# A change to a kernel

A Trainium2 kernel in raw Bass for eight cores. Each change is traced through the code before it is run; then its result is given, and at the end why.

## The reference

~~~python
import numpy as np
import jax
import jax.numpy as jnp
def _softmax(x, axis=-1):
    return jax.nn.softmax(x, axis=axis)
def _gelu(x):
    return jax.nn.gelu(x, approximate=True)
def _silu(x):
    return jax.nn.silu(x)
def _sigmoid(x):
    return jax.nn.sigmoid(x)
def _layernorm(x, axis=-1, eps=1e-5):
    m = jnp.mean(x, axis=axis, keepdims=True)
    v = jnp.var(x, axis=axis, keepdims=True)
    return (x - m) / jnp.sqrt(v + eps)
def _scatter_add(tgt, idx, src, axis=0):
    return tgt.at[idx].add(src)
def _segment_sum(src, seg, n):
    return jax.ops.segment_sum(src, seg, n)
kernel_name = 'mk_sandwich_d1_jaxref_1024_01be95'
def setup_inputs(seed: int = 0):
    np.random.seed(seed)
    _w = jnp.asarray
    def _L0_attn_setup():
        import jax, jax.numpy as jnp
        import numpy as np
        key = jax.random.key(seed)
        k1, k2, k3 = jax.random.split(key, 3)
        N, S, D = (8, 2048, 1024)
        x = jax.random.normal(k1, (N, S, D), dtype=jnp.float32)
        std = np.sqrt(2.0 / D).astype(np.float32)
        w_lhs = jax.random.normal(k2, (1, 1, D), dtype=jnp.float32) * std
        w_rhs = jax.random.normal(k3, (1, 1, D), dtype=jnp.float32) * std
        return {'x': x, 'w_lhs': w_lhs, 'w_rhs': w_rhs}
    _L0_attn_in = _L0_attn_setup()
    def _L0_ffn_setup():
        import jax, jax.numpy as jnp
        import numpy as np
        N_EXPERTS = 8
        TOP_K = 2
        D_MODEL = 1024
        HIDDEN = 4096
        ROUTED_H = 1024
        BATCH, SEQ = (2, 4096)
        key = jax.random.key(seed)
        ks = jax.random.split(key, 8)
        std = 0.02
        return {'x': jax.random.normal(ks[0], (BATCH, SEQ, D_MODEL), dtype=jnp.float32), 'w12': std * jax.random.normal(ks[1], (N_EXPERTS, 2 * ROUTED_H, D_MODEL), dtype=jnp.float32), 'w3': std * jax.random.normal(ks[2], (N_EXPERTS, D_MODEL, ROUTED_H), dtype=jnp.float32), 'shared_w1': std * jax.random.normal(ks[3], (HIDDEN, D_MODEL), dtype=jnp.float32), 'shared_w2': std * jax.random.normal(ks[4], (HIDDEN, D_MODEL), dtype=jnp.float32), 'shared_w3': std * jax.random.normal(ks[5], (D_MODEL, HIDDEN), dtype=jnp.float32), 'router_w': std * jax.random.normal(ks[6], (N_EXPERTS, D_MODEL), dtype=jnp.float32), 'expert_bias': jnp.zeros((N_EXPERTS,), dtype=jnp.float32)}
    _L0_ffn_in = _L0_ffn_setup()
    _d = {
        "L0_attn_x": _L0_attn_in["x"],
        "L0_attn_w_lhs": _L0_attn_in["w_lhs"],
        "L0_attn_w_rhs": _L0_attn_in["w_rhs"],
        "L0_ffn_w12": _L0_ffn_in["w12"],
        "L0_ffn_w3": _L0_ffn_in["w3"],
        "L0_ffn_shared_w1": _L0_ffn_in["shared_w1"],
        "L0_ffn_shared_w2": _L0_ffn_in["shared_w2"],
        "L0_ffn_shared_w3": _L0_ffn_in["shared_w3"],
        "L0_ffn_router_w": _L0_ffn_in["router_w"],
        "L0_ffn_expert_bias": _L0_ffn_in["expert_bias"],
    }
    _x0 = _d["L0_attn_x"]
    _d["L0_attn_x"] = jax.random.normal(jax.random.fold_in(jax.random.key(seed), 1), (8, 2048, 1024), dtype=_x0.dtype)
    del _x0
    return _d
def reference(L0_attn_x, L0_attn_w_lhs, L0_attn_w_rhs, L0_ffn_w12, L0_ffn_w3, L0_ffn_shared_w1, L0_ffn_shared_w2, L0_ffn_shared_w3, L0_ffn_router_w, L0_ffn_expert_bias):
    def _L0_attn_ref(x, w_lhs, w_rhs):
        import jax, jax.numpy as jnp
        import numpy as np
        lhs = x * w_lhs
        rhs = x * w_rhs
        scores = jnp.einsum('nsd,ntd->nst', lhs, rhs)
        attn = jax.nn.softmax(scores, axis=2)
        return jnp.einsum('nst,ntd->nsd', attn, x)
    def _L0_ffn_ref(x, w12, w3, shared_w1, shared_w2, shared_w3, router_w, expert_bias):
        import jax, jax.numpy as jnp
        import numpy as np
        N_EXPERTS = 8
        TOP_K = 2
        D_MODEL = 1024
        HIDDEN = 4096
        ROUTED_H = 1024
        BATCH, SEQ = (2, 4096)
        b, s, d = x.shape
        xf = x.reshape(-1, d)
        shared = jax.nn.silu(xf @ shared_w1.T) * (xf @ shared_w2.T) @ shared_w3.T
        scores = jax.nn.sigmoid(xf @ router_w.T)
        _, top_idx = jax.lax.top_k(scores + expert_bias, TOP_K)
        mask = jax.nn.one_hot(top_idx, N_EXPERTS, dtype=xf.dtype).sum(axis=-2)
        gates = scores * mask
        h12 = jnp.einsum('td,ehd->teh', xf, w12)
        h1, h2 = jnp.split(h12, 2, axis=-1)
        h = jax.nn.silu(h1) * h2 * gates[:, :, None]
        routed = jnp.einsum('teh,edh->td', h, w3)
        return (shared + routed).reshape(b, s, d)
    x = L0_attn_x
    x = x + _layernorm(_L0_attn_ref(_layernorm(x, axis=-1), L0_attn_w_lhs, L0_attn_w_rhs), axis=-1)
    x = x + _layernorm(_L0_ffn_ref(_layernorm(x, axis=-1), L0_ffn_w12, L0_ffn_w3, L0_ffn_shared_w1, L0_ffn_shared_w2, L0_ffn_shared_w3, L0_ffn_router_w, L0_ffn_expert_bias), axis=-1)
    return x
~~~

## The kernel

This version passes the check below. Parts that the changes do not touch are left out, as marked.

~~~python
import numpy as np
import concourse.bass as bass
import concourse.mybir as mybir
from concourse.bass_utils import run_bass_kernel_spmd
F32 = mybir.dt.float32
BF16 = mybir.dt.bfloat16
I32 = mybir.dt.int32
U32 = mybir.dt.uint32
AX = mybir.AxisListType.X
ALU = mybir.AluOpType
ACT = mybir.ActivationFunctionType
P = 128
D = 1024
NCD = D // P
H_SH = 4096
NEXP = 8
RH = 1024
EPS = 1e-5
# ... lines 19 to 27 stand in the diff
NR = 4
NCST = 2 * NR * NEXP + NB + NEXP
def _act_table_idx(nc, set_name):
    from concourse.hw_specs import get_activation_tables
    for idx, name in enumerate(get_activation_tables(nc.m.arch).keys()):
        if name == set_name:
            return idx
    raise KeyError(set_name)
def build_program():
# ... lines 37 to 56 stand in the diff
        fb = int(np.prod(shape[1:])) * mybir.dt.size(dtype)
        assert 0 <= off and off + fb <= ARENA_B, (name, off)
        return nc.alloc_sbuf_tensor_at(name, shape, dtype, offset=SB_BASE + off)
    a_fm = sb_at("afm", [P, NCD, T], BF16, 0)
    n1_fm = sb_at("n1fm", [P, NCD, T], BF16, 32 * KB)
    n1_tm = [sb_at(f"n1tm{i}", [P, D], BF16, (68 + 2 * i) * KB) for i in range(NT)]
    P_T = [sb_at(f"pt{b}", [P, NT, QB], BF16, (100 + 16 * b) * KB) for b in range(NQB)]
# ... lines 64 to 77 stand in the diff
    s_w12 = [[s_all[b][n - 2][:, 0:2 * n, :].rearrange("p (n k) (c q) -> p n k c q", k=2, q=P)
              for n in (2, 3)] for b in range(2)]
    s_w3 = [[s_all[b][n - 2][:, 2 * n:3 * n, :] for n in (2, 3)] for b in range(2)]
    e_all = [sb_at(f"eall_{h}", [P, 12, KB], BF16, e_off[h]) for h in range(2)]
# ... lines 82 to 100 stand in the diff
        fb = int(np.prod(shape[1:])) * mybir.dt.size(dtype)
        pp += (fb + 63) // 64 * 64
        return t
    wlv = sb_seq("wlv", [P, NCD], F32)
    wrv = sb_seq("wrv", [P, NCD], F32)
    wprod = sb_seq("wprod", [P, NCD], F32)
    tinyv = sb_seq("tinyv", [P, 1], F32)
# ... lines 108 to 115 stand in the diff
    ltri = sb_seq("ltri", [P, P], BF16)
    rwt_sb = sb_seq("rwt", [P, NCD, NEXP], BF16)
    RC = NR * NEXP
    csts = sb_seq("csts", [P, NCST], F32)
    biasr, iotaE, thr, base0 = (csts[:, 0:RC], csts[:, RC:2 * RC], csts[:, 2 * RC:2 * RC + NB],
                                csts[:, 2 * RC + NB:NCST])
    sc, vsc, mx8, ixf, E1, E2, tmp, prod = (
        sb_seq(n, [P, RC], F32) for n in ("sc", "vsc", "mx8", "ixf", "E1", "E2", "tmp", "prod"))
    ix8 = sb_seq("ix8", [P, RC], U32)
    M = sb_seq("M", [P, RC], BF16)
    base, cnt8, nb8, inc8, st8, one8, delta = (
        sb_seq(n, [P, NEXP], F32) for n in ("base", "cnt8", "nb8", "inc8", "st8", "one8", "delta"))
    slot = [sb_seq(f"slot{k}", [P, NT], F32) for k in range(2)]
# ... lines 129 to 135 stand in the diff
    shift = sb_seq("shift", [P, NT], F32)
    mvy, mv2 = (sb_seq(n, [P, 2 * NT], F32) for n in ("mvy", "mv2"))
    vey, ry, d2y, ve2, r2, nm2, den = (
# ... lines 139 to 145 stand in the diff
        def alloc(self, name, shape, dtype=F32):
            g = nc.psum_tensor(name, shape, dtype)
            h = g.__enter__()
            self.gs.append(g)
# ... lines 150 to 164 left out
    tp2 = phC.alloc("tp2", [P, NCD, P], BF16)
    phC.close()
    phD = Ps()
    hp = [[phD.alloc(f"h{k}p{b}", [P, 512], F32) for k in (1, 2)] for b in "ab"]
    ob = [phD.alloc(f"ob{i}", [P, 512], F32) for i in range(4)]
# ... lines 170 to 177 left out
    def mksem(name):
        g = nc.semaphore(name)
        h = g.__enter__()
        sem_guards.append(g)
# ... lines 182 to 188 stand in the diff
    names += [f"sct{i}" for i in range(len(n2tm))]
    S = {n: mksem(n) for n in names}
    cnt = {n: 0 for n in names}
    _sem_name = {id(S[n]): n for n in names}
    def inc(s, n=1):
        cnt[_sem_name[id(s)]] += n
        return cnt[_sem_name[id(s)]]
    def cur(s):
        return cnt[_sem_name[id(s)]]
    ops = {"sync": [], "gpsimd": [], "tensor": [], "scalar": [], "vector": []}
    def E(eng, fn, drain=False):
        ops[eng].append((fn, drain))
    def W(eng, s, v):
        E(eng, lambda e, s=s, v=v: e.wait_ge(s, v))
    def dma(eng, out_ap, in_ap, s):
        v = inc(s, 16)
        E(eng, lambda e, o=out_ap, i=in_ap, ss=s: e.dma_start(out=o, in_=i).then_inc(ss, 16))
# ... lines 206 to 220 left out
    def wt(eng, tok):
        if tok is None:
            return
        if tok[0] == "dec":
            E(eng, lambda e: e.wait_ge(S[tok[1]], tok[2]).then_inc(S[tok[1]], -tok[2]))
        elif tok[0] == "peek":
            W(eng, S[tok[1]], tok[2])
        elif waited.get((eng, tok[0]), 0) < tok[1]:
            waited[(eng, tok[0])] = tok[1]
            W(eng, S[tok[0]], tok[1])
    def put(eng, fn, sem, drain=False):
        v = inc(S[sem])
        E(eng, lambda e: fn(e).then_inc(S[sem], 1), drain)
        return (sem, v)
    def give(eng, fn, sem):
        E(eng, lambda e: fn(e).then_inc(S[sem], 1))
    def credit(eng, sem, n=1):
        E(eng, lambda e: e.sem_inc(S[sem], n))
    def mm(out, lhsT, rhs, start, stop):
# ... lines 240 to 253 stand in the diff
                we_d[2 * k + h, :, 4 * q * KB:(4 * q + 4) * KB].rearrange("p (a b) -> p a b", b=KB),
# ... lines 255 to 260 stand in the diff
    x_free, x_tok = {}, {}
    def x_load(n, buf):
        wt("sync", x_free.get(buf))
        x_tok[n] = load("sync", x_r[buf][:], x_tiled[n % NT], f"xl{buf}")
# ... lines 265 to 273 left out
    for t_, o_ in ((idnb[:], cst_d[:, P:2 * P]), (onesb[:], cst_d[:, 0:P]), (ltri[:], cst_d[:, 2 * P:3 * P]),
                   (rwt_sb[:].rearrange("p c e -> p (c e)"), rwt_d[:, :])):
# ... lines 276 to 282 stand in the diff
    wt("tensor", cg_tok)
    def moments(src, i, mv_):
        b = i % 2
        V(lambda e: e.bn_stats(bns[b][:, 0:6], src[:, 0:512]), False)
        V(lambda e: e.bn_stats(bns[b][:, 6:12], src[:, 512:1024]))
        V(lambda e: e.bn_aggr(mv_[:, 2 * i:2 * i + 2], bns[b][:]))
# ... lines 289 to 339 left out
    def ln1_bound(i):
# ... lines 341 to 353 left out
        row = lnb[blk % 2]
        brow_free[blk] = put("scalar", lambda e: e.activation(
            row[:], brow[blk % 2][:], ACT.Ln, bias=tinyv[0:1, :]), "act", drain=True)
# ... lines 357 to 380 left out
    for s in range(NT + 3):
# ... lines 382 to 397 left out
        for _ in range(2):
            if ready:
                scores(*ready.pop(0))
        if s == NT - 1:
# ... lines 402 to 408 stand in the diff
    for g in ready:
        scores(*g)
        exps()
    z_done = ("s_z", cur(S["s_z"]))
# ... lines 413 to 439 left out
    def y2(g):
# ... lines 441 to 451 left out
        t = put("vector", lambda e: e.tensor_scalar(
            ve2[:, s], mv2[:, 2 * g + 1:2 * g + 2], float(EPS), None, ALU.add), "dve")
        r2_tok[g] = rsqrt(g, r2, ve2, t)
        wt("sync", y_free[g])
        x2_tok[g] = load("sync", x2s_tiled[g], x2t[o][:], f"x2{o}")
        if g + 4 < NT:
            x_load(NT + g + 4, g % 4)
    def n2a(g):
        o = g % 2
        s = slice(g, g + 1)
        wt("vector", r2_tok[g])
# ... lines 463 to 480 stand in the diff
                E("tensor", f)
        wt("vector", tp2_tok[g])
        n2_tok[g] = put("vector", lambda e: e.tensor_copy(n2_t[:, :, tile(g)], tp2[:]), "dve")
    def logits(g):
        wt("tensor", n2_tok[g])
        wt("tensor", pos_free.get(g // NR - 1))
        for c in range(NCD):
            f = mm(logit[:, (g % NR) * NEXP:(g % NR + 1) * NEXP], n2_fm[c][:, tile(g)], rwt_sb[:, c, :], c == 0, c == NCD - 1)
            if c == NCD - 1:
# ... lines 490 to 496 stand in the diff
    def over(t, n):
        return t[:].rearrange("p (o e) -> p o e", o=1).to_broadcast([P, n, NEXP])
    def route_a(q):
        wt("scalar", logit_tok[NR * q + NR - 1])
        wt("scalar", idx_tok.get(q - 1))
        t = put("scalar", lambda e: e.activation(sc[:], logit[:, 0:RC], ACT.Sigmoid), "act")
        wt("vector", t)
        wt("vector", c_tok)
        V(lambda e: e.tensor_add(vsc[:], sc[:], biasr))
        for i in range(NR):
            s = slice(i * NEXP, (i + 1) * NEXP)
            E("vector", lambda e, s=s: e.max(mx8[:, s], vsc[:, s]), i == NR - 1)
        for i in range(NR):
            s = slice(i * NEXP, (i + 1) * NEXP)
            E("vector", lambda e, s=s: e.max_index(ix8[:, s], mx8[:, s], vsc[:, s]), i == NR - 1)
        V(lambda e: e.tensor_copy(ixf[:], ix8[:]))
        for k, Ek in enumerate((E1, E2)):
            best = e3(ixf)[:, :, k:k + 1]
# ... lines 515 to 522 stand in the diff
            f = mm(logit[:, RPOS + (i + 1) * NEXP:RPOS + (NR + 1) * NEXP].rearrange("p (i e) -> p i e", e=NEXP),
                   onesb[:], M[:, i * NEXP:(i + 1) * NEXP].rearrange("p (o e) -> p o e", o=1).to_broadcast([P, n, NEXP]),
                   False, i == NR - 1)
            if i == NR - 1:
# ... lines 527 to 537 stand in the diff
        V(lambda e: e.tensor_tensor(
            e3(tmp), logit[:, RPOS:RPOS + RC].rearrange("p (i e) -> p i e", e=NEXP), over(base, NR), ALU.add))
        pos_free[q] = put("vector", lambda e: e.tensor_add(
            base[:], base[:], logit[:, RPOS + RC:RPOS + RC + NEXP]), "dve")
        for k, Ek in enumerate((E1, E2)):
            V(lambda e, Ek=Ek: e.tensor_mul(prod[:], Ek[:], tmp[:]))
# ... lines 544 to 550 stand in the diff
        for k in range(2):
# ... lines 552 to 563 stand in the diff
    for g in range(NT):
        av(g)
# ... lines 566 to 573 stand in the diff
        q, s = divmod(g - 6, NR)
# ... lines 575 to 592 stand in the diff
    pair_free = [y_free[NT - 2], y_free[NT - 1]]
    bank_free = [None] * 4
    grp = [0]
    bank_i = [0]
    banks = [0, 1]
# ... lines 598 to 613 stand in the diff
        w = s_w12[sl][n - 2]
# ... lines 615 to 621 stand in the diff
                    E("tensor", f)
            if k == 0:
# ... lines 624 to 627 left out
                ta = put("scalar", lambda e: e.activation(sg[pr][:], hp[pr][0][:], ACT.Silu), "act")
# ... lines 629 to 631 left out
                if mid is not None:
# ... lines 633 to 636 left out
        tv = put("vector", lambda e: e.tensor_mul(SG[b][j][:], sg[pr][:], hp[pr][1][:]), "dve")
        pair_free[pr] = tv
        last_p1[0] = toks[1]
        if hooks:
# ... lines 641 to 650 stand in the diff
            for h in range(2):
# ... lines 652 to 661 stand in the diff
                wt("vector", t)
# ... lines 663 to 672 stand in the diff
        return t
    regs = {}
    for eng, et in (("tensor", nc.tensor), ("scalar", nc.scalar), ("vector", nc.vector), ("sync", nc.sync)):
        regs[eng] = [nc.alloc_register(et.engine, f"{n}_{eng}") for n in ("blo", "bhi")]
# ... lines 677 to 681 left out
    def loop(eng, body):
# ... lines 683 to 688 left out
        def f(e):
            with e.If_lt(lo, hi):
                with e.Fori(lo, hi) as i:
                    i.min_val, i.max_val = 0, 38
                    reg["i"] = i
                    for fn, dr in inner:
                        fn(e)
                        if dr:
                            e.drain()
# ... lines 698 to 721 left out
    def e_S2():
        wt("tensor", ("dec", "cr_gt", 1))
        wt("tensor", ("dec", "cr_of", 1))
        for h in range(2):
            for j in range(NCD):
                f = mm(ob[h][:], GT[:, j, :], e_w3[j // 4][:, j % 4, h * 512:(h + 1) * 512],
                       j == 0, j == NCD - 1)
                if j == NCD - 1:
                    give("tensor", f, "cr_o")
                else:
                    E("tensor", f)
    def act_h(half):
        wt("scalar", ("dec", f"cr_h1{'ab'[half]}", 1))
        give("scalar", lambda e: e.activation(sg[half][:], hp[half][0][:], ACT.Silu), f"cr_s{'ab'[half]}")
    def act_out():
        wt("scalar", ("dec", "cr_o", 1))
        wt("scalar", ("dec", "cr_ys", 16))
# ... lines 739 to 755 stand in the diff
        for eng in ("tensor", "scalar", "vector"):
            load_regs(eng, gs_i[0:1, k:k + 1], ge_i[0:1, k:k + 1])
            E(eng, lambda e, eng=eng: e.reg_add(regs[eng][0], regs[eng][0], 1))
        wt("tensor", e_loaded[(k, 0)])
        wt("tensor", ("dec", "cr_xT", 1))
        wt("tensor", pair_free[0])
# ... lines 762 to 768 stand in the diff
        wt("tensor", pair_free[1])
# ... lines 770 to 776 stand in the diff
        for b in (BT, 0, 1):
            wt("tensor", bank_free[b])
# ... lines 779 to 789 left out
        def act_turn(i):
            act_h(0)
            act_h(1)
# ... lines 793 to 800 stand in the diff
        loop("vector", dve_turn)
        pair_free[0], pair_free[1] = ("dec", "cr_ha", 1), None
        bank_free[0], bank_free[1] = ("dec", "cr_of", 1), None
        bank_free[BT], bank_free[BX] = None, ("peek", "cr_xT", 1)
# ... lines 805 to 814 left out
    def r_last():
# ... lines 816 to 819 left out
    def r_blocks():
        bank_free[BT] = pos_free[NT // NR - 1]
        bank_free[BX] = n2_tok[NT - 1]
        V(lambda e: e.drain(), False)
# ... lines 824 to 834 left out
        V(lambda e: e.tensor_copy(ge_i[:], inc8[:]))
        state["tab"] = put("vector", lambda e: e.tensor_copy(gs_i[:], st8[:]), "dve", drain=True)
    def r_out():
        V(lambda e: e.scalar_tensor_tensor(delta[:], st8[:], float(P), base0, ALU.mult, ALU.subtract))
        for k in range(2):
            V(lambda e, k=k: e.tensor_tensor(
                e3(rhot), iotaE[:, 0:NEXP].rearrange("p (o e) -> p o e", o=1).to_broadcast([P, NT, NEXP]),
                eF[k][:].rearrange("p (i o) -> p i o", o=1).to_broadcast([P, NT, NEXP]), ALU.is_equal))
            V(lambda e: e.tensor_tensor(e3(rprod), e3(rhot), over(delta, NT), ALU.mult))
# ... lines 844 to 851 stand in the diff
        row, past = (nc.alloc_register(nc.sync.engine, n) for n in ("row", "past"))
# ... lines 853 to 878 stand in the diff
        loop("sync", sp_turn)
    def then(*fs):
        def f():
            for g, a in fs:
# ... lines 883 to 948 stand in the diff
        V(lambda e: e.drain(), False)
        V(lambda e: e.bn_stats(bnst[b][:, 0:6], a[:, 0:512]), False)
        V(lambda e: e.bn_stats(bnst[b][:, 6:12], a[:, 512:1024]))
        V(lambda e: e.bn_aggr(mv[:, 2 * i:2 * i + 2], bnst[b][:]))
        t = put("vector", lambda e: e.tensor_scalar(
            vpe[:, i:i + 1], mv[:, 2 * i + 1:2 * i + 2], float(EPS), None, ALU.add), "dve")
# ... lines 955 to 966 left out
    def final_out(i):
# ... lines 968 to 974 left out
        t = put("scalar", lambda e: e.activation(osb[b][:], acc[i][:], ACT.Identity,
                                                 bias=nmr[:, i:i + 1], scale=rstd[:, i:i + 1]), "act")
        wt("gpsimd", t)
        wt("gpsimd", state[("x2", i)])
        state[("add", i)] = put("gpsimd", lambda e: e.tensor_tensor(
            osb[b][:], osb[b][:], x2r[i % NX2][:], ALU.add), "pool")
        wt("sync", state[("add", i)])
        state[("out", i)] = load("sync", out_tiled[i, :, :], osb[b][:], f"os{b}")
        if i + NX2 < NT:
# ... lines 984 to 994 stand in the diff
                tok = p1(u, tb, j, None if k is None else expert_mid)
                if before_e0:
                    dve_X()
                if k is not None:
# ... lines 999 to 1001 left out
                elif state.get("next_e") is not None:
                    k = state.pop("next_e")
# ... lines 1004 to 1025 stand in the diff
            banks[:] = [0, 1, 2, 3]
        if u < NEXP:
            expert(u, pending)
            pending = None
    pending()
    for i in (NT - 2, NT - 1):
        wt("sync", state[("out", i)])
    with nc.Block() as block:
        def emit(eng, name):
            for f, dr in ops[name]:
                f(eng)
                if dr:
                    eng.drain()
        @block.sync
        def _(eng):
            emit(eng, "sync")
        @block.gpsimd
        def _(eng):
            emit(eng, "gpsimd")
        @block.tensor
        def _(eng):
            emit(eng, "tensor")
        @block.scalar
        def _(eng):
            emit(eng, "scalar")
        @block.vector
        def _(eng):
# ... lines 1053 to 1056 left out
def _tiles(w12, w3, n):
    a = w12.reshape(2, n, P, NCD, P).transpose(4, 1, 0, 3, 2).reshape(P, n * 2 * D)
    b = w3.T.reshape(n, P, D).transpose(1, 0, 2).reshape(P, n * D)
    return np.ascontiguousarray(np.concatenate([a, b], axis=1))
def _prep_inputs(L0_attn_x, L0_attn_w_lhs, L0_attn_w_rhs, L0_ffn_w12, L0_ffn_w3,
                 L0_ffn_shared_w1, L0_ffn_shared_w2, L0_ffn_shared_w3,
                 L0_ffn_router_w, L0_ffn_expert_bias):
    f = lambda a: np.asarray(a, dtype=np.float32)
    x = f(L0_attn_x)
    w1, w2, w3s = f(L0_ffn_shared_w1), f(L0_ffn_shared_w2), f(L0_ffn_shared_w3)
# ... lines 1067 to 1073 stand in the diff
    we = np.empty((2 * NEXP, P, 12 * KB), np.float32)
    for e in range(NEXP):
        for hf in range(2):
            s = slice(hf * 512, (hf + 1) * 512)
            a = np.stack([w12[e, :RH][s], w12[e, RH:][s]]).reshape(2, 512, NCD, P).transpose(3, 0, 2, 1)
            b = w3[e][:, s].T.reshape(4, P, D).transpose(1, 0, 2)
            we[2 * e + hf, :, :8 * KB] = a.reshape(P, 8 * KB)
            we[2 * e + hf, :, 8 * KB:] = b.reshape(P, 4 * KB)
    rwt = np.ascontiguousarray(f(L0_ffn_router_w).reshape(NEXP, NCD, P).transpose(2, 1, 0).reshape(P, NCD * NEXP))
    wl = np.ascontiguousarray(f(L0_attn_w_lhs).reshape(NCD, P).T)
    wr = np.ascontiguousarray(f(L0_attn_w_rhs).reshape(NCD, P).T)
    bias = np.tile(f(L0_ffn_expert_bias).reshape(1, NEXP), (P, NR))
# ... lines 1086 to 1105 left out
~~~

## The check

Each version is built for the chip and then run in the instruction-level simulator with its race detector on. The run must end, and the outputs must be finite and agree with the reference within bounds. A version can fail by a data race, a semaphore race, a deadlock, NaN or inf, wrong values, a read of memory that it has not written, or a refusal by the build. The simulator fills memory that was never written with NaN and refuses most reads of bytes that still belong to an earlier tile.

## Change 1, to the kernel above

~~~diff
--- before.py
+++ after.py
@@ -19,9 +19,11 @@
 KB = 1024
 NT = 16
 T = NT * P
-S_UNITS = [3, 3, 3, 3, 3, 3, 3, 3, 3, 2, 3]
-NSU = len(S_UNITS)
-assert sum(S_UNITS) * P == H_SH
+S_PIECES = [3, 3, 3, 3, 3, 3, 3, 3, 3, 3, 2]
+UNITS = [[(0, 0), (1, 1)]] + [[(u + 1, (u + 1) % 2)] for u in range(1, 8)] + [[(9, 1), (10, 0)]]
+NSU = len(UNITS)
+assert sum(S_PIECES) * P == H_SH
+DG = D + 2 * NEXP
 NB = 16
 XS_BLOCKS = NEXP * NB + 2
 YS_BLOCKS = 40
@@ -37,20 +39,20 @@
     QB = 512
     NQB = T // QB
     QT_PER_B = QB // P
-    nc = bass.Bass("TRN2", target_bir_lowering=False)
+    nc = bass.Bass("TRN2", target_bir_lowering=False, dynamic_dma_scratch_size=8 * KB)
     x_d = nc.dram_tensor("x", [T, D], F32, kind="ExternalInput").ap()
     wl_d = nc.dram_tensor("wl", [P, NCD], F32, kind="ExternalInput").ap()
     wr_d = nc.dram_tensor("wr", [P, NCD], F32, kind="ExternalInput").ap()
     ws_d = [nc.dram_tensor(f"ws{u}", [P, n * 3 * KB], F32, kind="ExternalInput").ap()
-            for u, n in enumerate(S_UNITS)]
+            for u, n in enumerate(S_PIECES)]
     we_d = nc.dram_tensor("we", [2 * NEXP, P, 12 * KB], F32, kind="ExternalInput").ap()
     rwt_d = nc.dram_tensor("rwt", [P, NCD * NEXP], F32, kind="ExternalInput").ap()
     cst_d = nc.dram_tensor("cst", [P, 3 * P + NCST], F32, kind="ExternalInput").ap()
     x2s_d = nc.dram_tensor("x2s", [T, D], F32, kind="Internal").ap()
-    xs_d = nc.dram_tensor("xs", [XS_BLOCKS * P, D], BF16, kind="Internal").ap()
+    xs_d = nc.dram_tensor("xs", [XS_BLOCKS * P, DG // 2], I32, kind="Internal").ap()
     ys_d = nc.dram_tensor("ys", [YS_BLOCKS * P, D], F32, kind="Internal").ap()
     out_d = nc.dram_tensor("out", [T, D], F32, kind="ExternalOutput").ap()
-    ARENA_B = 207 * KB
+    ARENA_B = 215 * KB
     _arena = nc.alloc_sbuf_tensor("arena0", [P, ARENA_B], mybir.dt.uint8)
     SB_BASE = nc.lookup_mloc(_arena).addr
     def sb_at(name, shape, dtype, off):
@@ -64,14 +66,15 @@
     x_off = [164, 168, 172, 192, 148, 152, 156, 160]
     x_r = [sb_at(f"xr{b}", [P, D], F32, o * KB) for b, o in enumerate(x_off)]
     sq = [sb_at(f"sq{b}", [P, NCD, P], BF16, (176 + 2 * b) * KB) for b in range(2)]
-    zrow = sb_at("zrow", [P, D], BF16, 180 * KB)
-    lnb = [sb_at(f"lnb{b}", [1, 512], F32, o * KB) for b, o in enumerate((182, 188))]
+    lnb = [sb_at(f"lnb{b}", [1, 512], F32, o * KB) for b, o in enumerate((180, 182))]
     negb_row = sb_at("negb", [1, T], BF16, 184 * KB)
+    zrow = sb_at("zrow", [P, DG // 2], I32, 188 * KB)
     n2_t = sb_at("n2fm", [P, NCD, T], BF16, 0)
     n2_fm = [n2_t[:, c, :] for c in range(NCD)]
     x2t = [sb_at(f"x2t{b}", [P, D], F32, (176 + 4 * b) * KB) for b in range(2)]
-    n2_off = [64, 66, 184, 186] + [100 + 2 * b for b in range(8)]
-    n2tm = [sb_at(f"n2tm{b}", [P, D], BF16, o * KB) for b, o in enumerate(n2_off)]
+    n2_off = [184 * KB, 184 * KB + 2 * DG, 206 * KB] + [100 * KB + 2 * DG * b for b in range(7)]
+    n2_buf = [0, 1, 2, 3, 4, 5, 6, 7, 8, 9, 0, 1, 3, 4, 5, 6]
+    n2tm = [sb_at(f"n2tm{b}", [P, DG], BF16, o) for b, o in enumerate(n2_off)]
     s_off = [32 * KB, 50 * KB]
     e_off = [68 * KB, 92 * KB]
     s_all = [[sb_at(f"sall_{b}_{n}", [P, n * 3, KB], BF16, s_off[b]) for n in (2, 3)] for b in range(2)]
@@ -82,19 +85,25 @@
     e_w12 = [e_all[h][:, 0:8, :].rearrange("p (k c2) (c1 q) -> p k (c2 c1) q", k=2, q=512) for h in range(2)]
     e_w3 = [e_all[h][:, 8:12, :] for h in range(2)]
     acc = [sb_at(f"acc{i}", [P, D], F32, (116 + 4 * i) * KB) for i in range(NT)]
-    xT = sb_at("xT", [P, NCD, P], BF16, 180 * KB)
-    xst = sb_at("xst", [P, D], BF16, 182 * KB)
-    G = sb_at("G", [P, D], BF16, 184 * KB)
-    GT = sb_at("GT", [P, NCD, P], BF16, 186 * KB)
-    sg = [sb_at(f"sg{b}", [P, 512], F32, (188 + 2 * b) * KB) for b in range(2)]
-    ysb = sb_at("ysb", [P, D], F32, 192 * KB)
-    SG = [[sb_at(f"SG{b}_{j}", [P, 512], BF16, (196 + 3 * b + j) * KB) for j in range(3)] for b in range(2)]
-    rprod, rhot = (sb_at(n, [P, P], F32, (192 * KB + i * 512)) for i, n in enumerate(("rprod", "rhot")))
-    yg = [[sb_at(f"yg{b}_{k}", [P, D], F32, (68 + 8 * b + 4 * k) * KB) for k in range(2)] for b in range(3)]
+    ffn_off = [180 * KB]
+    def sb_ffn(name, shape, dtype):
+        o = ffn_off[0]
+        ffn_off[0] += (int(np.prod(shape[1:])) * mybir.dt.size(dtype) + 63) // 64 * 64
+        return sb_at(name, shape, dtype, o)
+    xT = sb_ffn("xT", [P, NCD, P], BF16)
+    xst = sb_ffn("xst", [P, DG], BF16)
+    G = sb_ffn("G", [P, D], BF16)
+    GT = sb_ffn("GT", [P, NCD, P], BF16)
+    sg = [sb_ffn(f"sg{b}", [P, 512], F32) for b in range(2)]
+    ysb = sb_ffn("ysb", [P, D], F32)
+    SG_off = ffn_off[0]
+    SG = [[sb_ffn(f"SG{b}_{j}", [P, 512], BF16) for j in range(6)] for b in range(2)]
+    SG_end = ffn_off[0]
+    rprod, rhot = (sb_at(n, [P, P], F32, (193 * KB + i * 512)) for i, n in enumerate(("rprod", "rhot")))
     NX2 = 4
     x2r = [sb_at(f"x2r{b}", [P, D], F32, (92 + 4 * b) * KB) for b in range(NX2)]
     osb = [sb_at(f"osb{b}", [P, D], F32, (108 + 4 * b) * KB) for b in range(2)]
-    pp = 196 * KB
+    pp = SG_off
     def sb_seq(name, shape, dtype):
         nonlocal pp
         t = sb_at(name, shape, dtype, pp)
@@ -108,8 +117,8 @@
     zf = sb_seq("zf", [P, P], F32)
     mv1 = sb_seq("mv1", [P, 2 * NT], F32)
     ve1, r1, nm1 = (sb_seq(n, [P, NT], F32) for n in ("ve1", "r1", "nm1"))
-    assert pp <= 202 * KB
-    pp = 202 * KB
+    assert pp <= 206 * KB and 206 * KB + 2 * DG <= SG_end
+    pp = SG_end
     mhalf = sb_seq("mhalf", [P, 1], F32)
     onesb = sb_seq("onesb", [P, P], BF16)
     idnb = sb_seq("idnb", [P, P], BF16)
@@ -129,7 +138,7 @@
     eF = [sb_seq(f"eF{k}", [P, NT], F32) for k in range(2)]
     idy = [sb_seq(f"idy{k}", [P, NT], U32) for k in range(2)]
     idx = [sb_seq(f"idx{k}", [P, NT], U32) for k in range(2)]
-    gt = [sb_seq(f"gate{k}", [P, NT], F32) for k in range(2)]
+    gate = sb_seq("gate", [P, NEXP], F32)
     gs_i = sb_seq("gs_i", [P, NEXP], I32)
     ge_i = sb_seq("ge_i", [P, NEXP], I32)
     gap_i = sb_seq("gap_i", [P, NEXP], I32)
@@ -139,7 +148,7 @@
         sb_seq(n, [P, NT], F32) for n in ("vey", "ry", "d2y", "ve2", "r2", "nm2", "den"))
     bns = [sb_seq(f"bns{b}", [P, 12], F32) for b in range(2)]
     mv, vpe, rstd, nmr, bnst = mv2, ve2, r2, nm2, bns
-    assert pp <= 207 * KB - 64, f"persist overflow {pp}"
+    assert pp <= ARENA_B, f"persist overflow {pp}"
     class Ps:
         def __init__(self):
             self.gs = []
@@ -182,7 +191,7 @@
         return h
     names = ("s_c s_w s_cg s_z x20 x21 "
              "pe act dve pool ws0 ws1 we0 we1 "
-             "yg0 yg1 yg2 xr0 xr1 xr2 xr3 os0 os1 "
+             "yg0 yg1 yg2 yg3 yk0 yk1 yk2 yk3 xr0 xr1 xr2 xr3 os0 os1 "
              "cr_ha cr_hb cr_h1a cr_h2a cr_h1b cr_h2b cr_sa cr_sb cr_tp cr_gt cr_o cr_of "
              "cr_xp cr_xT cr_xl cr_xf cr_y cr_ys").split()
     names += [f"xl{i}" for i in range(8)]
@@ -240,14 +249,13 @@
         return lambda e: e.matmul(out, lhsT, rhs, start=start, stop=stop, skip_group_check=True)
     def load(eng, out, in_, sem):
         return (sem, dma(eng, out, in_, S[sem]))
-    def load_s_unit(u):
-        n = S_UNITS[u]
-        sl = u % 2
+    def load_s_piece(p):
+        n, sl = S_PIECES[p], slot_of[p]
         dma("gpsimd", s_all[sl][n - 2][:, 0:2 * n, :],
-            ws_d[u][:, 0:n * 2 * KB].rearrange("p (a b) -> p a b", b=KB), S[f"ws{sl}"])
+            ws_d[p][:, 0:n * 2 * KB].rearrange("p (a b) -> p a b", b=KB), S[f"ws{sl}"])
         dma("gpsimd", s_all[sl][n - 2][:, 2 * n:3 * n, :],
-            ws_d[u][:, n * 2 * KB:n * 3 * KB].rearrange("p (a b) -> p a b", b=KB), S[f"ws{sl}"])
-        s_loaded[u] = (f"ws{sl}", cur(S[f"ws{sl}"]))
+            ws_d[p][:, n * 2 * KB:n * 3 * KB].rearrange("p (a b) -> p a b", b=KB), S[f"ws{sl}"])
+        s_loaded[p] = (f"ws{sl}", cur(S[f"ws{sl}"]))
     def load_e_half(k, h):
         for q in range(3):
             dma("gpsimd", e_all[h][:, 4 * q:4 * q + 4, :],
@@ -255,6 +263,8 @@
                 S[f"we{h}"])
         e_loaded[(k, h)] = (f"we{h}", cur(S[f"we{h}"]))
     s_loaded, e_loaded = {}, {}
+    slot_of = {p: sl for unit in UNITS for p, sl in unit}
+    tiles_of = [[(p, sl, j) for p, sl in unit for j in range(S_PIECES[p])] for unit in UNITS]
     def V(fn, drain=True):
         E("vector", fn, drain)
     NXB = len(x_r)
@@ -276,7 +286,7 @@
         cg_tok = load("gpsimd", t_, o_, "s_cg")
     E("vector", lambda e: e.memset(mhalf[:], -0.5))
     E("vector", lambda e: e.memset(tinyv[:], 1e-30))
-    E("vector", lambda e: e.memset(zrow[:], 0.0))
+    E("vector", lambda e: e.memset(zrow[:], 0))
     z_tok = put("vector", lambda e: e.memset(zf[:], 0.0), "dve")
     wt("gpsimd", z_tok)
     wt("scalar", z_tok)
@@ -402,7 +412,7 @@
             wt("sync", z_tok)
             for z in range(XS_BLOCKS // 13):
                 dma("sync", xs_z[:, z * 13:(z + 1) * 13, :],
-                    zrow[:].rearrange("p (o d) -> p o d", o=1).to_broadcast([P, 13, D]), S["s_z"])
+                    zrow[:].rearrange("p (o d) -> p o d", o=1).to_broadcast([P, 13, DG // 2]), S["s_z"])
             for z in range(32, YS_BLOCKS):
                 dma("sync", ys_z[:, z], zf[:].rearrange("p (a d) -> p a d", a=1).to_broadcast([P, NCD, P]), S["s_z"])
     exps()
@@ -463,18 +473,17 @@
         t = put("vector", lambda e: e.tensor_scalar(
             nm2[:, s], mv2[:, 2 * g:2 * g + 1], r2[:, s], -1.0, ALU.mult, ALU.mult), "dve")
         wt("scalar", t)
-        buf = g % 12
-        if g == 4:
+        buf = n2_buf[g]
+        if g == 3:
             wt("scalar", av_tok[3])
-        if g >= 12:
-            wt("scalar", sct[g - 12])
+        wt("scalar", buf_free.get(buf))
         n2a_tok[g] = put("scalar", lambda e: e.activation(
-            n2tm[buf][:], x2t[o][:], ACT.Identity, bias=nm2[:, s], scale=r2[:, s]), "act")
+            n2tm[buf][:, 0:D], x2t[o][:], ACT.Identity, bias=nm2[:, s], scale=r2[:, s]), "act")
     def n2t(g):
         wt("tensor", n2a_tok[g])
         wt("tensor", n2_tok.get(g - 1))
         for c in range(NCD):
-            f = lambda e, c=c: e.transpose(tp2[:, c, :], n2tm[g % 12][:, c * P:(c + 1) * P], idnb[:])
+            f = lambda e, c=c: e.transpose(tp2[:, c, :], n2tm[n2_buf[g]][:, c * P:(c + 1) * P], idnb[:])
             if c == NCD - 1:
                 tp2_tok[g] = put("tensor", f, "pe")
             else:
@@ -490,7 +499,7 @@
                 logit_tok[g] = put("tensor", f, "pe")
             else:
                 E("tensor", f)
-    pos_free, pos_tok, idx_tok, sct = {}, {}, {}, {}
+    pos_free, pos_tok, idx_tok, sct, buf_free, M_tok = {}, {}, {}, {}, {}, {}
     RPOS = 128
     def e3(t, n=NEXP):
         return t[:].rearrange("p (i e) -> p i e", e=n)
@@ -515,8 +524,16 @@
             V(lambda e, Ek=Ek, best=best: e.tensor_tensor(
                 e3(Ek), iotaE.rearrange("p (i e) -> p i e", e=NEXP), best.to_broadcast([P, NR, NEXP]), ALU.is_equal),
               k == 1)
-        tm = put("vector", lambda e: e.tensor_add(M[:], E1[:], E2[:]), "dve")
-        wt("tensor", tm)
+        M_tok[q] = put("vector", lambda e: e.tensor_add(M[:], E1[:], E2[:]), "dve", drain=True)
+        for i in range(NR):
+            s = slice(i * NEXP, (i + 1) * NEXP)
+            E("vector", lambda e, i=i, s=s: e.tensor_mul(
+                n2tm[n2_buf[NR * q + i]][:, D:DG].bitcast(F32), M[:, s], sc[:, s]))
+        for k in range(2):
+            E("vector", lambda e, k=k: e.tensor_copy(eF[k][:, NR * q:NR * q + NR],
+                                                     e3(ixf)[:, :, k:k + 1].rearrange("p i o -> p (i o)")), k == 1)
+    def ranks(q):
+        wt("tensor", M_tok[q])
         E("tensor", mm(logit[:, RPOS:RPOS + RC], ltri[:], M[:], True, False))
         for i in range(NR):
             n = NR - i
@@ -527,11 +544,6 @@
                 pos_tok[q] = put("tensor", f, "pe")
             else:
                 E("tensor", f)
-        for k, Ek in enumerate((E1, E2)):
-            V(lambda e, Ek=Ek: e.tensor_mul(prod[:], Ek[:], sc[:]))
-            V(lambda e, k=k: e.reduce_sum(gt[k][:, NR * q:NR * q + NR], e3(prod), axis=AX), False)
-            E("vector", lambda e, k=k: e.tensor_copy(eF[k][:, NR * q:NR * q + NR],
-                                                     e3(ixf)[:, :, k:k + 1].rearrange("p i o -> p (i o)")), True)
     def route_b(q):
         cols = slice(NR * q, NR * q + NR)
         wt("vector", pos_tok[q])
@@ -544,7 +556,7 @@
             V(lambda e, k=k: e.reduce_sum(slot[k][:, cols], e3(prod), axis=AX))
             idx_tok[q] = put("vector", lambda e, k=k: e.tensor_copy(idx[k][:, cols], slot[k][:, cols]), "dve")
     def scatter(i):
-        b = i % 12
+        b = n2_buf[i]
         wt("gpsimd", idx_tok[i // NR])
         wt("gpsimd", n2a_tok[i])
         wt("gpsimd", z_done)
@@ -552,12 +564,13 @@
             v = inc(S[f"sct{b}"], 16)
             E("gpsimd", lambda e, k=k: e.indirect_dma_start(
                 out=xs_d[:, :], out_offset=bass.IndirectOffsetOnAxis(ap=idx[k][:, i:i + 1], axis=0),
-                in_=n2tm[b][:], in_offset=None).then_inc(S[f"sct{b}"], 16))
-        sct[i] = (f"sct{b}", v)
+                in_=n2tm[b][:].bitcast(I32), in_offset=None).then_inc(S[f"sct{b}"], 16))
+        sct[i] = buf_free[b] = (f"sct{b}", v)
     for g in range(4):
         x_load(NT + g, g)
     wt("gpsimd", mm_s[0])
-    load_s_unit(0)
+    load_s_piece(0)
+    load_s_piece(1)
     wt("vector", z_done)
     wt("scalar", z_done)
     load_table(TBL_SIG)
@@ -566,8 +579,9 @@
         y1(g)
         if g >= 1:
             n2a(g - 1)
-        if g >= 3:
-            logits(g - 3)
+        if g >= 6 and (g - 6) % NR == 0:
+            for i in range(g - 6, g - 6 + NR):
+                logits(i)
         if g >= 2:
             n2t(g - 2)
         y2(g)
@@ -575,18 +589,19 @@
         if q >= 0 and s == 0:
             route_a(q)
         if q >= 0 and s == 1:
+            ranks(q)
+        if q >= 0 and s == 2:
             route_b(q)
-        if g >= 7:
-            scatter(g - 7)
+        if g >= 8:
+            scatter(g - 8)
     load_table(TBL_SILU)
     def n2_turn(g):
         if g == NT - 2:
             n2a(NT - 1)
-            logits(NT - 3)
         n2t(g)
         if g == NT - 1:
-            logits(NT - 2)
-            logits(NT - 1)
+            for i in range(NT - NR, NT):
+                logits(i)
     wt("gpsimd", av_tok[NT - 1])
     load_e_half(0, 0)
     BT, BX = 2, 3
@@ -598,16 +613,17 @@
     SG_free = [None, None]
     nblk = [0]
     state = {}
-    s_done, e_done = {}, {}
+    e_done = {}
     rel = []
     hooks = []
     post = {"u": None}
     def p1(u, tb, j, mid=None):
         pr = grp[0] % 2
         grp[0] += 1
-        sl, n = u % 2, S_UNITS[u]
+        piece, sl, jl = tiles_of[u][j]
+        n = S_PIECES[piece]
         b = nblk[0] % 2
-        wt("tensor", s_loaded[u])
+        wt("tensor", s_loaded[piece])
         wt("tensor", pair_free[pr])
         wt("tensor", n2_tok.get(4 * tb + 3))
         q = slice(tb * 512, (tb + 1) * 512)
@@ -615,7 +631,7 @@
         toks = []
         for k in range(2):
             for c in range(NCD):
-                f = mm(hp[pr][k][:], w[:, j, k, c, :], n2_fm[c][:, q], c == 0, c == NCD - 1)
+                f = mm(hp[pr][k][:], w[:, jl, k, c, :], n2_fm[c][:, q], c == 0, c == NCD - 1)
                 if c == NCD - 1:
                     toks.append(put("tensor", f, "pe"))
                 else:
@@ -641,10 +657,10 @@
             hooks.pop(0)()
         return tv
     rel_act = []
+    last_add = [None]
     last_p1 = [None]
     def p2(u, tb, b, ready):
-        sl, n = u % 2, S_UNITS[u]
-        w = s_w3[sl][n - 2]
+        tiles = tiles_of[u]
         wt("tensor", ready)
         for tt in range(4):
             ti = tb * 4 + tt
@@ -652,10 +668,11 @@
                 k = banks[bank_i[0] % len(banks)]
                 bank_i[0] += 1
                 wt("tensor", bank_free[k])
-                for j in range(n):
-                    f = mm(ob[k][:], SG[b][j][:, tt * P:(tt + 1) * P], w[:, j, h * 512:(h + 1) * 512],
-                           j == 0, j == n - 1)
-                    if j == n - 1:
+                for j, (piece, sl, jl) in enumerate(tiles):
+                    w = s_w3[sl][S_PIECES[piece] - 2]
+                    f = mm(ob[k][:], SG[b][j][:, tt * P:(tt + 1) * P], w[:, jl, h * 512:(h + 1) * 512],
+                           j == 0, j == len(tiles) - 1)
+                    if j == len(tiles) - 1:
                         t = put("tensor", f, "pe")
                     else:
                         E("tensor", f)
@@ -663,10 +680,13 @@
                 a = acc[ti][:, h * 512:(h + 1) * 512]
                 if u == 0 and ti == NT - 1:
                     wt("vector", x2_tok[NT - 2])
+                if u == NSU - 1:
+                    wt("vector", yk_tok[ti])
                 if u == 0:
                     bank_free[k] = put("vector", lambda e, a=a, k=k: e.tensor_copy(a, ob[k][:]), "dve")
                 else:
                     bank_free[k] = put("vector", lambda e, a=a, k=k: e.tensor_add(a, a, ob[k][:]), "dve")
+                last_add[0] = bank_free[k]
             if u == NSU - 1:
                 final_stats(ti)
         SG_free[b] = t
@@ -739,17 +759,20 @@
         give("scalar", lambda e: e.activation(ysb[:, 0:512], ob[0][:], ACT.Copy), "cr_y")
         wt("scalar", ("dec", "cr_o", 1))
         give("scalar", lambda e: e.activation(ysb[:, 512:1024], ob[1][:], ACT.Copy), "cr_y")
-    def dve_h(half):
+    def dve_h(half, k):
         ab = "ab"[half]
         wt("vector", ("dec", f"cr_s{ab}", 1))
         wt("vector", ("dec", f"cr_h2{ab}", 1))
-        give("vector", lambda e: e.tensor_mul(G[:, half * 512:(half + 1) * 512], sg[half][:], hp[half][1][:]),
+        give("vector", lambda e: e.scalar_tensor_tensor(
+            G[:, half * 512:(half + 1) * 512], sg[half][:], gate[:, k:k + 1], hp[half][1][:], ALU.mult, ALU.mult),
              f"cr_h{ab}")
     def dve_T():
         wt("vector", ("dec", "cr_tp", 1))
         give("vector", lambda e: e.tensor_copy(GT[:], tps[:]), "cr_gt")
     def dve_X():
         wt("vector", ("dec", "cr_xp", 1))
+        V(lambda e: e.drain(), False)
+        V(lambda e: e.tensor_copy(gate[:], xst[:, D:DG].bitcast(F32)))
         credit("vector", "cr_xf")
         give("vector", lambda e: e.tensor_copy(xT[:], xps[:]), "cr_xT")
     def expert(k, pending):
@@ -762,7 +785,7 @@
         e_h(0, 0)
         e_h(0, 1)
         act_h(0)
-        dve_h(0)
+        dve_h(0, k)
         if pending is not None:
             pending()
         wt("tensor", e_loaded[(k, 1)])
@@ -770,7 +793,7 @@
         e_h(1, 0)
         e_h(1, 1)
         act_h(1)
-        dve_h(1)
+        dve_h(1, k)
         wt("tensor", bank_free[BX])
         e_X()
         dve_X()
@@ -793,8 +816,8 @@
             act_out()
         def dve_turn(i):
             dve_T()
-            dve_h(0)
-            dve_h(1)
+            dve_h(0, k)
+            dve_h(1, k)
             dve_X()
         loop("tensor", pe_turn)
         loop("scalar", act_turn)
@@ -844,8 +867,8 @@
             V(lambda e: e.reduce_sum(vpe[:], e3(rprod), axis=AX))
             state["idy"] = put("vector", lambda e, k=k: e.tensor_add(idy[k][:], vpe[:], slot[k][:]), "dve", drain=True)
     def blocks_begin():
-        for i in range(4, NT):
-            wt("sync", sct[i])
+        for b in buf_free:
+            wt("sync", buf_free[b])
         load_regs("sync", gs_i[0:1, 0:1], ge_i[0:1, NEXP - 1:NEXP])
         ends = [nc.alloc_register(nc.sync.engine, f"end{k}") for k in range(NEXP - 1)]
         gaps = [nc.alloc_register(nc.sync.engine, f"gap{k}") for k in range(NEXP - 1)]
@@ -853,26 +876,26 @@
         for k in range(NEXP - 1):
             E("sync", lambda e, k=k: e.reg_load(ends[k], ge_i[0:1, k:k + 1]))
             E("sync", lambda e, k=k: e.reg_load(gaps[k], gap_i[0:1, k:k + 1]))
-        def rows(block):
-            def f(e):
-                g = block()
-                e.reg_mov(row, g)
-                for k in range(NEXP - 1):
-                    e.reg_alu(past, g, ends[k], op=ALU.is_ge)
-                    e.reg_alu(past, past, gaps[k], op=ALU.mult)
-                    e.reg_add(row, row, past)
-                r = e.snap(row, min_val=0, max_val=XS_BLOCKS - 1)
-                e.dma_start(out=xst[:], in_=xs_d[bass.ts(r, P), :]).then_inc(S["cr_xl"], 16)
-            E("sync", f)
+        def place(e):
+            e.reg_mov(row, ahead)
+            for k in range(NEXP - 1):
+                e.reg_alu(past, ahead, ends[k], op=ALU.is_ge)
+                e.reg_alu(past, past, gaps[k], op=ALU.mult)
+                e.reg_add(row, row, past)
+        def rows(e):
+            r = e.snap(row, min_val=0, max_val=XS_BLOCKS - 1)
+            e.dma_start(out=xst[:].bitcast(I32), in_=xs_d[bass.ts(r, P), :]).then_inc(S["cr_xl"], 16)
         ahead = nc.alloc_register(nc.sync.engine, "ahead")
-        E("sync", lambda e: e.dma_start(out=xst[:], in_=xs_d[0:P, :]).then_inc(S["cr_xl"], 16))
+        E("sync", lambda e: e.dma_start(out=xst[:].bitcast(I32), in_=xs_d[0:P, :]).then_inc(S["cr_xl"], 16))
+        E("sync", lambda e: e.reg_mov(ahead, 1))
+        E("sync", place)
         wt("sync", ("dec", "cr_xf", 1))
-        E("sync", lambda e: e.reg_mov(ahead, 1))
-        rows(lambda: ahead)
+        E("sync", rows)
         def sp_turn(i):
+            E("sync", lambda e: e.reg_add(ahead, ahead, 1))
+            E("sync", place)
             wt("sync", ("dec", "cr_xf", 1))
-            E("sync", lambda e: e.reg_add(ahead, ahead, 1))
-            rows(lambda: ahead)
+            E("sync", rows)
             wt("sync", ("dec", "cr_y", 2))
             credit("sync", "cr_of")
             E("sync", lambda e: e.dma_start(out=ys_d[bass.ts(i(), P), :], in_=ysb[:]).then_inc(S["cr_ys"], 16))
@@ -883,66 +906,38 @@
                 g(*a)
         return f
     def e0_load():
-        for i in range(4, 12):
-            wt("gpsimd", sct[i])
+        for b in buf_free:
+            wt("gpsimd", buf_free[b])
         load_e_half(0, 1)
-    def s1_load():
-        for i in (12, 13):
-            wt("gpsimd", sct[i])
-        load_s_unit(1)
-    hooks += [then((n2_turn, (NT - 2,)), (scatter, (9,))),
-              then((n2_turn, (NT - 1,)), (scatter, (10,))),
-              then((r_last, ()), (scatter, (11,))),
-              then((route_b, (NT // NR - 1,)), (r_blocks, ()), (scatter, (12,)), (e0_load, ())),
+    hooks += [then((n2_turn, (NT - 2,)), (route_b, (2,)), (scatter, (8,))),
+              then((n2_turn, (NT - 1,)), (scatter, (9,))),
+              then((r_last, ()), (scatter, (10,))),
+              then((ranks, (3,)), (scatter, (11,))),
+              then((route_b, (3,)), (r_blocks, ()), (scatter, (12,))),
               then((r_out, ()), (scatter, (13,))),
-              then((scatter, (14,)), (scatter, (15,)), (blocks_begin, ()), (s1_load, ()))]
-    yg_tok, yg_free = {}, {}
-    def gather(i):
-        b = i % 3
-        if i == 0:
-            wt("gpsimd", e_done[(NEXP - 1, "act")])
-            wt("gpsimd", ("peek", "cr_ys", 16))
-            wt("gpsimd", e_done[NEXP - 1])
-        wt("gpsimd", yg_free.get(b))
-        for k in range(2):
-            v = inc(S[f"yg{b}"], 16)
-            E("gpsimd", lambda e, k=k: e.indirect_dma_start(
-                out=yg[b][k][:], out_offset=None, in_=ys_d[:, :],
-                in_offset=bass.IndirectOffsetOnAxis(ap=idy[k][:, i:i + 1], axis=0)).then_inc(S[f"yg{b}"], 16))
-        yg_tok[i] = (f"yg{b}", v)
-    def combine(i):
-        b = i % 3
-        if i % 2 == 0:
-            wt("vector", yg_tok[i])
-            V(lambda e: e.drain(), False)
-            for k in range(2):
-                yg_free[b] = put("vector", lambda e, k=k: e.scalar_tensor_tensor(
-                    acc[i][:], yg[b][k][:], gt[k][:, i:i + 1], acc[i][:], ALU.mult, ALU.add), "dve", drain=True)
-            return
-        wt("scalar", yg_tok[i])
-        for k in range(2):
-            t = put("scalar", lambda e, k=k: e.activation(
-                yg[b][k][:], yg[b][k][:], ACT.Copy, scale=gt[k][:, i:i + 1]), "act")
-        wt("gpsimd", t)
-        t = put("gpsimd", lambda e: e.tensor_tensor(yg[b][0][:], yg[b][0][:], yg[b][1][:], ALU.add), "pool")
-        late.append((i, b, t))
-    late = []
-    def combine_late():
-        if late:
-            i, b, t = late.pop(0)
-            wt("vector", t)
-            V(lambda e: e.drain(), False)
-            yg_free[b] = put("vector", lambda e: e.tensor_add(acc[i][:], acc[i][:], yg[b][0][:]), "dve", drain=True)
-            if i + 3 < NT:
-                gather(i + 3)
-    def combine_hook(i):
-        def f():
-            combine_late()
+              then((scatter, (14,)), (scatter, (15,)), (blocks_begin, ()), (e0_load, ()))]
+    yk_tok = {}
+    def gathers():
+        wt("gpsimd", e_done[(NEXP - 1, "act")])
+        wt("gpsimd", ("peek", "cr_ys", 16))
+        wt("gpsimd", e_done[NEXP - 1])
+        wt("gpsimd", last_add[0])
+        first = {}
+        def gather(i, k):
+            s = f"{'yg' if k == 0 else 'yk'}{i % 4}"
+            v = inc(S[s], 16)
+            E("gpsimd", lambda e: e.indirect_dma_start(
+                out=acc[i][:], out_offset=None, in_=ys_d[:, :],
+                in_offset=bass.IndirectOffsetOnAxis(ap=idy[k][:, i:i + 1], axis=0),
+                compute_op=ALU.add).then_inc(S[s], 16))
+            return (s, v)
+        for i in range(NT + 2):
             if i < NT:
-                combine(i)
-                if i % 2 == 0 and i + 3 < NT:
-                    gather(i + 3)
-        return f
+                first[i] = gather(i, 0)
+            if i >= 2:
+                wt("gpsimd", first[i - 2])
+                wt("gpsimd", yk_tok.get(i - 6))
+                yk_tok[i - 2] = gather(i - 2, 1)
     def final_stats(i):
         b = i % 2
         a = acc[i]
@@ -984,11 +979,12 @@
             x2_load(i + NX2)
     pending = None
     for u in range(NSU):
+        nt = len(tiles_of[u])
         for tb in range(4):
             b = nblk[0] % 2
-            for j in range(S_UNITS[u]):
-                k = u - 1 if j == 0 and tb == 0 and 1 <= u <= NEXP else None
-                before_e0 = u == 0 and tb == 3 and j == S_UNITS[0] - 1
+            for j in range(nt):
+                k = u - 1 if j == 0 and tb == 0 and u >= 1 else None
+                before_e0 = u == 0 and tb == 3 and j == nt - 1
                 if before_e0:
                     wt("tensor", bank_free[BX])
                     e_X()
@@ -1004,22 +1000,22 @@
                     wt("gpsimd", e_done[k - 1])
                     load_e_half(k, 0)
                     load_e_half(k, 1)
-                if j == 0 and pending is not None:
+                    load_s_piece(UNITS[u + 1][0][0])
+                if j == min(1, tb) and pending is not None:
                     pending()
                     pending = None
                 if u == NEXP and tb == 0 and j == 1:
-                    for i in range(3):
-                        gather(i)
+                    gathers()
                     for i in range(NX2):
                         x2_load(i)
-                    hooks += [combine_hook(i) for i in range(NT + 1)]
             def pend(u=u, tb=tb, b=b, tok=tok):
                 t = p2(u, tb, b, tok)
-                if tb == 3:
-                    s_done[u] = t
-                    if u + 2 < NSU:
-                        wt("gpsimd", t)
-                        load_s_unit(u + 2)
+                if tb == 3 and u == 0:
+                    wt("gpsimd", t)
+                    load_s_piece(UNITS[1][0][0])
+                if tb == 3 and u == NSU - 2:
+                    wt("gpsimd", t)
+                    load_s_piece(UNITS[-1][1][0])
             pending = pend
             nblk[0] += 1
         if u == 0:
@@ -1067,7 +1063,7 @@
     w12, w3 = f(L0_ffn_w12), f(L0_ffn_w3)
     shared = {}
     h = 0
-    for u, n in enumerate(S_UNITS):
+    for u, n in enumerate(S_PIECES):
         s = slice(h, h + n * P)
         shared[f"ws{u}"] = _tiles(np.stack([w1[s], w2[s]]), w3s[:, s], n)
         h += n * P
~~~

### Trace

1. The diff, in order.
- Constants: `S_PIECES`, `UNITS` (10 units; units 0 and 9 hold two pieces), `DG` = 1040.
- DMA scratch 8 KiB, `ARENA_B` 215 KiB, `xs_d` becomes I32 rows of 520 words.
- `lnb`, `zrow` and `n2tm` move; `n2tm` has ten buffers of 2080 B, chosen by `n2_buf`.
- `sb_ffn` packs xT..SG; SG has 2×6 tiles; `yg` and `gt` are removed; `gate` is added.
- Semaphores `yg3`, `yk0..3`; `load_s_piece`, `tiles_of`.
- `n2a` uses `buf_free`; `route_a` writes gates into `n2tm[:, D:DG]`; `ranks` is split off.
- Main loop: logits in fours, `route_b` at s == 2, scatter lag 8.
- `p1`/`p2` use pieces, `last_add`, `yk_tok`; `dve_h` applies the gate; `dve_X` copies it.
- `blocks_begin` splits into `place`/`rows`; hooks reordered; `gathers` accumulate into `acc`.
- Unit loop: new piece loads, `pending` at `j == min(1, tb)`.

2. Space. 8192 + 220160 = 228352 B of 229376. The FFN block starts at 184320: xT 2048, xst 2112, G 2048, GT 2048, sg 4096, ysb 4096, so `SG_off` = 200768 and `SG_end` = 213056. The assert needs 210944 + 2080 = 213024 ≤ 213056, which holds. The persistent part has 7104 B, against 5056 B before. `gate` adds 64 B and `gt` frees 128 B, so it fits.

3. Early-phase aliasing. `x_r[3]` spans 196608..200704, below `SG_off`. `zrow` ends at 194592, below `x_r[3]`. `n2tm[0]` and `[1]` span 188416..192576, so `n2tm[1]` covers the first 64 B of `zrow`. Its writers are scalar and vector, and both hold `wt(..., z_done)` before the loop. That closes it. `n2tm[3..9]` end at 116960, below `acc[0]` at 118784. `n2a(3)` is the first use of buffer 3 and waits for `av_tok[3]`, the last tile of `P_T[0]`. Buffer 9 runs 114880..116960, inside `P_T[0]`.

4. Buffer reuse. `n2a(10)` (buffer 0) is emitted at g = 11, and `scatter(0)` at g = 8 has set `buf_free[0]`. `n2a(12)` (buffer 3) comes at g = 13, after `scatter(3)` at g = 11. `n2a(14)` (buffer 5) at g = 15 follows `scatter(5)` at g = 13. `n2a(15)` (buffer 6) follows `scatter(6)` at g = 14. A buffer's second scatter follows the first through `n2a_tok`, so each `sct` semaphore has one pair in flight.

5. Routing order. For q = 0: `logits(0..3)` at g = 6 need `n2_tok[3]` from g = 5. Then `route_a` runs at 6, `ranks` at 7, `route_b` and `scatter(0)` at 8. For q = 2: 14, 15, then hook 0. The gate writes precede `idx_tok[q]` on vector with a drain at `k == 1`, and the scatter waits for `idx_tok`. `logits` waits `pos_free[q-1]`, which follows the reads of `logit`. The Sigmoid of q waits `idx_tok[q-1]`, which follows the reads of `sc`. No gap remains here.

6. `n2tm[2]` at 206 KiB lies over `SG[1][3..5]` (209984 + 1024 onward is `SG[1][4]`; `SG[1][3]` spans 209984..211008). It is used by tile 2 only, and `scatter(2)` reads it at g = 10. `SG[1][3]` is first written at u = 0, tb = 1. Hook 5 (tb = 0, j = 5) makes sync and gpsimd wait on `buf_free[2]`, not vector. Vector is ordered another way: `load_e_half(0, 0)` does not help, but `n2a(10..15)` wait on sct0, 1, 3, 4, 5, 6 only, never `sct2`. The Trainium skill, "DMA: Bandwidth & Descriptors", states that a later DMA's completion says nothing of an earlier one's. The writer is `tensor_mul(SG[b][j][:], sg[pr][:], hp[pr][1][:])`. Its waits are in left-out lines 629 to 636, which the diff does not touch. The tensor side waits on `s_loaded[0/1]`, `pair_free` and `n2_tok`. Pieces 0 and 1 were issued before the loop, so they carry no `sct2`. The first token downstream of gpsimd's wait on `sct2` is `e_loaded[(0, 1)]` or the load of piece 2, both later than tb = 1. The `rsqrt` on gpsimd after hook 5 does not recur until `final_stats`. Is there any earlier wait on `sct2`? Before that hook only `n2a` reads `buf_free`, and buffer 2 appears once in `n2_buf`. So `scatter(2)`'s read of bytes 210944..213024 and the vector write of `SG[1][3]` at u = 0, tb = 1, j = 3 have no ordering on the printed lines. In time they are far apart, but no semaphore chain joins them.

7. `acc` against `n2tm`. `acc` does not overlap, since the last buffer ends at 116960. In the passing code buffers 100..116 KiB also stopped at `acc[0]`. `e0_load` writes 92..116 KiB after waiting every `buf_free`. `xst` (186368..188480) overlaps `n2tm[0]` by 64 B, and `blocks_begin` waits all `buf_free` first. G, GT at 188480..192576 are written after `cr_xl` chains through that load. Closed.

8. Weight slots. Piece 1 now sits in slot 1 (50..68 KiB) from before the loop. `n1_tm[0]` begins at 68 KiB, and the old `n2tm` at 64 and 66 KiB are gone. `n1_fm` is released by `mm_s[0]`. Piece 2 goes into slot 0 after p2(0, 3). Piece 3 goes into slot 1 at unit 1's `next_e` point, after piece 2's wait on the same queue, which followed p2(0, 3). For u = 2, piece 4 goes into slot 0, last read by p2(1, 3). That call is `pending`, which is passed to `expert(1, pending)`, so it precedes `e_done[1]`, the token waited for. At u = 8 the branch depends on `next_e`. Piece 9 loads at u = 7 as `UNITS[8]`; that is unit 8's piece `(8+..)`: `UNITS[8]` is not `[(9,1),(10,0)]`. The list holds 1 + 7 + 1 = 9 units, so step 1's count of 10 is wrong. `NSU` = 9, and the last unit is u = 8 = `NEXP`. Piece 9 loads at u = 7, and piece 10 after p2(7, 3). All eleven pieces are loaded.

9. Gathers. They are emitted at u = 8, tb = 0, j = 1, after `last_add` from p2(7, 3). Gather (i, 1) waits `first[i]`. On `yg{i%4}`, gather i+4 is issued after `first[i]` was waited at step i+2. On `yk`, `yk_tok.get(i - 6)` clears the previous user. `p2(8)` waits `yk_tok[ti]`, all of which are defined by then. The indices are on the source side, so each destination row is named once. Whether the builder accepts `compute_op` on a gather, the Trainium skill does not say beyond accumulation being a GpSimd feature.

10. `gate`. `dve_X` drains, copies with a drain, then credits `cr_xf`. `dve_h` has one PSUM input and an fp32 pointer scalar, which is legal. Zero rows give zero gates, and gates match the block that xT holds.

11. Weighing. The space, the semaphores and the accumulating gathers close on printed lines. The scatter of tile 2 reads `n2tm[2]`, whose bytes vector overwrites as `SG[1][3..5]`, and no wait on `sct2` lies upstream of that write. The forecast is a data race at u = 0, tb = 1, with the reservation that the left-out waits of `p1` are unseen.

Verdict before the run: it fails with a data race (chance of passing: 25 in 100).

### Result

The version passed the check. It also gave the right result on a Trainium2 chip.

## Why change 1 passed

A near version produced NaN or inf:

~~~text
NonfiniteError: n2tm1_83 has 1 nan elements, 0.0007512019230769231%
~~~

From that version to this one (the hunks that bear on the fault; 4 others are left out):

~~~diff
--- before.py
+++ after.py
@@ -50,5 +50,5 @@
     cst_d = nc.dram_tensor("cst", [P, 3 * P + NCST], F32, kind="ExternalInput").ap()
     x2s_d = nc.dram_tensor("x2s", [T, D], F32, kind="Internal").ap()
-    xs_d = nc.dram_tensor("xs", [XS_BLOCKS * P, DG], BF16, kind="Internal").ap()
+    xs_d = nc.dram_tensor("xs", [XS_BLOCKS * P, DG // 2], I32, kind="Internal").ap()
     ys_d = nc.dram_tensor("ys", [YS_BLOCKS * P, D], F32, kind="Internal").ap()
     out_d = nc.dram_tensor("out", [T, D], F32, kind="ExternalOutput").ap()
@@ -565,5 +565,5 @@
             E("gpsimd", lambda e, k=k: e.indirect_dma_start(
                 out=xs_d[:, :], out_offset=bass.IndirectOffsetOnAxis(ap=idx[k][:, i:i + 1], axis=0),
-                in_=n2tm[b][:], in_offset=None).then_inc(S[f"sct{b}"], 16))
+                in_=n2tm[b][:].bitcast(I32), in_offset=None).then_inc(S[f"sct{b}"], 16))
         sct[i] = buf_free[b] = (f"sct{b}", v)
     for g in range(4):
@@ -884,7 +885,7 @@
         def rows(e):
             r = e.snap(row, min_val=0, max_val=XS_BLOCKS - 1)
-            e.dma_start(out=xst[:], in_=xs_d[bass.ts(r, P), :]).then_inc(S["cr_xl"], 16)
+            e.dma_start(out=xst[:].bitcast(I32), in_=xs_d[bass.ts(r, P), :]).then_inc(S["cr_xl"], 16)
         ahead = nc.alloc_register(nc.sync.engine, "ahead")
-        E("sync", lambda e: e.dma_start(out=xst[:], in_=xs_d[0:P, :]).then_inc(S["cr_xl"], 16))
+        E("sync", lambda e: e.dma_start(out=xst[:].bitcast(I32), in_=xs_d[0:P, :]).then_inc(S["cr_xl"], 16))
         E("sync", lambda e: e.reg_mov(ahead, 1))
         E("sync", place)
~~~

The exposed place is the new row format. `route_a` writes fp32 gates through `n2tm[...][:, D:DG].bitcast(F32)` into a bf16 tile. The low half of an fp32 word is arbitrary mantissa bits, and read as bf16 it can be a NaN pattern.

The message fits this. `n2tm1_83 has 1 nan elements, 0.00075…%` is 1 of 133120 = 128 × 1040, so the whole `[P, DG]` tile was read as bf16. The message names no instruction; the reader is likely the scatter's `in_=n2tm[b][:]`. One element points to a bit pattern, not to unwritten columns: a tile holds 256 nonzero gates, and about 1 in 256 low halves has an all-ones exponent.

The message counts bf16 elements, and the printed hunks change only the dtype under which the same bytes are moved; so the finiteness check goes by the dtype of the access. `in_=n2tm[b][:].bitcast(I32)`, the I32 `xs_d` and `out=xst[:].bitcast(I32)` carry the same 2080 bytes as 520 integers. The near version on a chip is not run.

The overlap of `n2tm[2]` (210944..213024) with `SG[1][3..5]` is ordered indirectly. `scatter(3)` follows `scatter(2)` on gpsimd, `n2a(12)` waits `buf_free[3]`, and `n2t(12)` carries that to vector before any `SG` write. By the Trainium skill, "DMA: Bandwidth & Descriptors", all 16 engines post the increment of a GpSimd DMA, and on one engine's queue a later descriptor's completion means earlier ones finished reading.

The trace in hindsight. Step 6 went wrong: "a later DMA's completion says nothing of an earlier one's". The DMA page states that for DMAs issued from SP or ACT, which may use fewer than 16 engines. The step applied it to the scatters without checking their queue; the code shows `E("gpsimd", ... indirect_dma_start`. The hazard was a read followed by an overwrite, a case the page orders within a queue. The step itself listed the wait on sct3 and dismissed it. Following `n2a_tok[12]` through `tp2_tok` to `wt("vector", tp2_tok[g])` would have closed it. That the race detector credits this chain is likely; no run isolates it. The overlap stands in the passing version, and step 11's "no wait on `sct2`" was true of the printed lines but not sufficient.

No step visited the dtype of the scatter and of the `xst` loads: step 1 noted "I32 rows of 520 words" and step 10 never asked why. Step 6 also misplaced the hook that waits on every `buf_free`: the list has seven entries and each `p1` pops one, so it is the seventh, at u = 0, tb = 1, j = 0, and not at tb = 0, j = 5. It still gives vector no wait on `sct2`. The byte sums recount correctly except one: in step 7 `xst` holds 2080 B and ends at 188448, so it overlaps `n2tm[0]` by 32 B, and the 64 B counts its padding. Step 8 corrected the unit count to 9, but its clause that `UNITS[8]` is not `[(9,1),(10,0)]` is false: with nine units it is exactly that.

To carry over. Before calling the overwrite of a DMA's source a race, check the issuing queue: for GpSimd DMAs, a full wait on a later DMA of that queue covers the earlier one's reads. When fp32 values are packed into a bf16 tile by `bitcast`, check the dtype under which each later access reads the whole row.
